# Scheduling of the batch-pipelined decoder layer: lifetime of the scan pools over the final batch, and issue order of the next batch's front stage, delta and spread inside the scan loop

A Trainium2 kernel in Tile, reviewed for correctness before it was run.

## The reference

~~~python
import numpy as np
import jax
import jax.numpy as jnp
def _softmax(x, axis=-1):
    return jax.nn.softmax(x, axis=axis)
def _gelu(x):
    return jax.nn.gelu(x, approximate=True)
def _silu(x):
    return jax.nn.silu(x)
def _sigmoid(x):
    return jax.nn.sigmoid(x)
def _layernorm(x, axis=-1, eps=1e-05):
    m = jnp.mean(x, axis=axis, keepdims=True)
    v = jnp.var(x, axis=axis, keepdims=True)
    return (x - m) / jnp.sqrt(v + eps)
def _scatter_add(tgt, idx, src, axis=0):
    return tgt.at[idx].add(src)
def _segment_sum(src, seg, n):
    return jax.ops.segment_sum(src, seg, n)
kernel_name = 'mk_decoder_preln_d1_seqx_r4_462381'
def setup_inputs(seed: int=0):
    np.random.seed(seed)
    _w = jnp.asarray
    def _rec_inputs():
        import jax
        import jax.numpy as jnp
        _rk = jax.random.key(seed)
        x = -0.000125 + 0.9999 * jax.random.normal(jax.random.fold_in(_rk, 1), (4, 512, 512), jnp.float32)
        _lenS = 512 - jax.random.randint(jax.random.fold_in(_rk, 7), (4,), 0, max(1, 512 // 4) + 1, jnp.int32)
        _lenS2 = 512 - jax.random.randint(jax.random.fold_in(_rk, 8), (4,), 0, max(1, 512 // 4) + 1, jnp.int32)
        fside_BxS2xS2_0 = -3.05549e-07 + 0.0199987 * jax.random.normal(jax.random.fold_in(_rk, 11), (4, 512, 512), jnp.float32)
        _ctx_1024P = jax.random.normal(jax.random.fold_in(_rk, 12), (4, 16, 256), jnp.float32)
        _ctx_1024c = jax.random.dirichlet(jax.random.fold_in(_rk, 512), 0.3 * jnp.ones((16,), jnp.float32), (4, 512))
        _ctx_1024t = jnp.einsum('bsk,bkd->bsd', _ctx_1024c, _ctx_1024P)
        _ctx_1024t = _ctx_1024t * jax.lax.rsqrt(jnp.mean(jnp.square(_ctx_1024t)) + 1e-12) * 0.953939
        ctx_1024 = 6.82029e-06 + 0.0200006 * (_ctx_1024t + 0.3 * jax.random.normal(jax.random.fold_in(_rk, 612), (4, 512, 256), jnp.float32))
        return (x, fside_BxS2xS2_0, ctx_1024)
    x, fside_BxS2xS2_0, ctx_1024 = _rec_inputs()
    def _L0_attn_setup():
        import jax, jax.numpy as jnp
        import numpy as np
        B_, L_, DM, DI, DS, DTR, DC = (1, 512, 512, 1024, 16, 128, 4)
        key = jax.random.key(seed)
        ks = jax.random.split(key, 8)
        s = lambda k, shape, scale: jax.random.normal(k, shape, jnp.float32) * scale
        inp = {'hidden_states': s(ks[0], (B_, L_, DM), 1.0), 'in_proj_weight': s(ks[1], (2 * DI, DM), DM ** (-0.5)), 'conv1d_weight': s(ks[2], (DI, 1, DC), DC ** (-0.5)), 'x_proj_weight': s(ks[3], (DTR + 2 * DS, DI), DI ** (-0.5)), 'dt_proj_weight': s(ks[4], (DI, DTR), DTR ** (-0.5)), 'out_proj_weight': s(ks[5], (DM, DI), DI ** (-0.5))}
        dt = jnp.exp(jax.random.uniform(ks[6], (DI,), jnp.float32) * (np.log(0.1) - np.log(0.001)) + np.log(0.001))
        dt = jnp.clip(dt, 0.0001, None)
        inp['dt_proj_bias'] = dt + jnp.log(-jnp.expm1(-dt))
        inp['A_log'] = jnp.log(jnp.tile(jnp.arange(1, DS + 1, dtype=jnp.float32), (DI, 1)))
        inp['D'] = jnp.ones((DI,), jnp.float32)
        return inp
    _L0_attn_all = _L0_attn_setup()
    _L0_attn_in = {k: v for k, v in _L0_attn_all.items() if k in ('in_proj_weight', 'conv1d_weight', 'x_proj_weight', 'dt_proj_weight', 'dt_proj_bias', 'A_log', 'D', 'out_proj_weight')}
    del _L0_attn_all
    def _L0_xattn_setup():
        import jax, jax.numpy as jnp
        import numpy as np
        EPS = 1e-06
        QMAX = 127.0
        def _smooth_quant_linear(x, w):
            amax_x = jnp.max(jnp.abs(x), axis=0)
            amax_w = jnp.max(jnp.abs(w), axis=0)
            s = jnp.sqrt(jnp.maximum(amax_x, EPS) / jnp.maximum(amax_w, EPS))
            s = jnp.maximum(s, EPS)
            xs = x / s
            ws = w * s
            x_scale = jnp.maximum(jnp.max(jnp.abs(xs), axis=-1, keepdims=True), EPS) / QMAX
            w_scale = jnp.maximum(jnp.max(jnp.abs(ws), axis=-1, keepdims=True), EPS) / QMAX
            x_q = jnp.clip(jnp.round(xs / x_scale), -QMAX, QMAX)
            w_q = jnp.clip(jnp.round(ws / w_scale), -QMAX, QMAX)
            return x_q @ w_q.T * x_scale * w_scale.T
        def _expert_forward(xe, guw, dw):
            h = _smooth_quant_linear(xe, guw)
            gate, up = jnp.split(h, 2, axis=-1)
            a = jax.nn.silu(gate) * up
            return _smooth_quant_linear(a, dw)
        key = jax.random.key(seed)
        k1, k2, k3 = jax.random.split(key, 3)
        E, T, D, I = (8, 512, 512, 256)
        x = jax.random.normal(k1, (E, T, D), dtype=jnp.float32)
        gate_up_weight = jax.random.normal(k2, (E, 2 * I, D), dtype=jnp.float32) * 0.02
        down_weight = jax.random.normal(k3, (E, D, I), dtype=jnp.float32) * 0.02
        return {'x': x, 'gate_up_weight': gate_up_weight, 'down_weight': down_weight}
    _L0_xattn_all = _L0_xattn_setup()
    _L0_xattn_in = {k: v for k, v in _L0_xattn_all.items() if k in ()}
    del _L0_xattn_all
    def _L0_ffn_setup():
        import jax, jax.numpy as jnp
        import numpy as np
        H = 512
        E = 16
        I = 128
        IS = 512
        TOP_K = 2
        B, S = (1, 512)
        key = jax.random.key(seed)
        ks = jax.random.split(key, 9)
        std = 0.02
        return {'hidden_states': jax.random.normal(ks[0], (B, S, H), dtype=jnp.float32), 'gate_w': jax.random.normal(ks[1], (E, H), dtype=jnp.float32) * std, 'w1': jax.random.normal(ks[2], (E, I, H), dtype=jnp.float32) * std, 'w2': jax.random.normal(ks[3], (E, H, I), dtype=jnp.float32) * std, 'w3': jax.random.normal(ks[4], (E, I, H), dtype=jnp.float32) * std, 'ws_gate': jax.random.normal(ks[5], (IS, H), dtype=jnp.float32) * std, 'ws_up': jax.random.normal(ks[6], (IS, H), dtype=jnp.float32) * std, 'ws_down': jax.random.normal(ks[7], (H, IS), dtype=jnp.float32) * std, 'shared_gate_w': jax.random.normal(ks[8], (1, H), dtype=jnp.float32) * std}
    _L0_ffn_all = _L0_ffn_setup()
    _L0_ffn_in = {k: v for k, v in _L0_ffn_all.items() if k in ('gate_w', 'w1', 'w2', 'w3', 'ws_gate', 'ws_up', 'ws_down', 'shared_gate_w')}
    del _L0_ffn_all
    return {'x': x, 'fside_BxS2xS2_0': fside_BxS2xS2_0, 'ctx_1024': ctx_1024, 'L0_attn_in_proj_weight': _L0_attn_in['in_proj_weight'], 'L0_attn_conv1d_weight': _L0_attn_in['conv1d_weight'], 'L0_attn_x_proj_weight': _L0_attn_in['x_proj_weight'], 'L0_attn_dt_proj_weight': _L0_attn_in['dt_proj_weight'], 'L0_attn_dt_proj_bias': _L0_attn_in['dt_proj_bias'], 'L0_attn_A_log': _L0_attn_in['A_log'], 'L0_attn_D': _L0_attn_in['D'], 'L0_attn_out_proj_weight': _L0_attn_in['out_proj_weight'], 'L0_ffn_gate_w': _L0_ffn_in['gate_w'], 'L0_ffn_w1': _L0_ffn_in['w1'], 'L0_ffn_w2': _L0_ffn_in['w2'], 'L0_ffn_w3': _L0_ffn_in['w3'], 'L0_ffn_ws_gate': _L0_ffn_in['ws_gate'], 'L0_ffn_ws_up': _L0_ffn_in['ws_up'], 'L0_ffn_ws_down': _L0_ffn_in['ws_down'], 'L0_ffn_shared_gate_w': _L0_ffn_in['shared_gate_w']}
def reference(x, fside_BxS2xS2_0, ctx_1024, L0_attn_in_proj_weight, L0_attn_conv1d_weight, L0_attn_x_proj_weight, L0_attn_dt_proj_weight, L0_attn_dt_proj_bias, L0_attn_A_log, L0_attn_D, L0_attn_out_proj_weight, L0_ffn_gate_w, L0_ffn_w1, L0_ffn_w2, L0_ffn_w3, L0_ffn_ws_gate, L0_ffn_ws_up, L0_ffn_ws_down, L0_ffn_shared_gate_w):
    import jax
    import jax.numpy as jnp
    def _L0_attn_ref(hidden_states, in_proj_weight, conv1d_weight, x_proj_weight, dt_proj_weight, dt_proj_bias, A_log, D, out_proj_weight):
        import jax, jax.numpy as jnp
        import numpy as np
        B_, L_, DM, DI, DS, DTR, DC = (1, 512, 512, 1024, 16, 128, 4)
        b, l, dm = hidden_states.shape
        di, ds = A_log.shape
        xz = jnp.einsum('ed,bld->bel', in_proj_weight, hidden_states)
        x, z = (xz[:, :di], xz[:, di:])
        x = jax.lax.conv_general_dilated(x, conv1d_weight, window_strides=(1,), padding=[(DC - 1, 0)], dimension_numbers=('NCH', 'OIH', 'NCH'), feature_group_count=di)
        x = jax.nn.silu(x)
        x_dbl = jnp.einsum('pd,bdl->blp', x_proj_weight, x)
        dt, Bc, Cc = jnp.split(x_dbl, [DTR, DTR + ds], axis=-1)
        delta = jnp.einsum('dr,blr->bld', dt_proj_weight, dt) + dt_proj_bias
        delta = jax.nn.softplus(delta)
        A = -jnp.exp(A_log)
        u = jnp.transpose(x, (0, 2, 1))
        def step(h, inputs):
            d_t, B_t, C_t, u_t = inputs
            dA = jnp.exp(d_t[..., None] * A)
            h = h * dA + (d_t * u_t)[..., None] * B_t[:, None, :]
            y = jnp.einsum('bdn,bn->bd', h, C_t)
            return (h, y)
        h0 = jnp.zeros((b, di, ds), hidden_states.dtype)
        xs = (jnp.swapaxes(delta, 0, 1), jnp.swapaxes(Bc, 0, 1), jnp.swapaxes(Cc, 0, 1), jnp.swapaxes(u, 0, 1))
        _, ys = jax.lax.scan(step, h0, xs)
        y = jnp.swapaxes(ys, 0, 1) + u * D
        y = y * jax.nn.silu(jnp.transpose(z, (0, 2, 1)))
        return jnp.einsum('md,bld->blm', out_proj_weight, y)
    def _L0_xattn_ref(x, gate_up_weight, down_weight):
        import jax, jax.numpy as jnp
        import numpy as np
        EPS = 1e-06
        QMAX = 127.0
        def _smooth_quant_linear(x, w):
            amax_x = jnp.max(jnp.abs(x), axis=0)
            amax_w = jnp.max(jnp.abs(w), axis=0)
            s = jnp.sqrt(jnp.maximum(amax_x, EPS) / jnp.maximum(amax_w, EPS))
            s = jnp.maximum(s, EPS)
            xs = x / s
            ws = w * s
            x_scale = jnp.maximum(jnp.max(jnp.abs(xs), axis=-1, keepdims=True), EPS) / QMAX
            w_scale = jnp.maximum(jnp.max(jnp.abs(ws), axis=-1, keepdims=True), EPS) / QMAX
            x_q = jnp.clip(jnp.round(xs / x_scale), -QMAX, QMAX)
            w_q = jnp.clip(jnp.round(ws / w_scale), -QMAX, QMAX)
            return x_q @ w_q.T * x_scale * w_scale.T
        def _expert_forward(xe, guw, dw):
            h = _smooth_quant_linear(xe, guw)
            gate, up = jnp.split(h, 2, axis=-1)
            a = jax.nn.silu(gate) * up
            return _smooth_quant_linear(a, dw)
        return jax.vmap(_expert_forward)(x, gate_up_weight, down_weight)
    def _L0_ffn_ref(hidden_states, gate_w, w1, w2, w3, ws_gate, ws_up, ws_down, shared_gate_w):
        import jax, jax.numpy as jnp
        import numpy as np
        H = 512
        E = 16
        I = 128
        IS = 512
        TOP_K = 2
        B, S = (1, 512)
        b, s, h = hidden_states.shape
        x = hidden_states.reshape(-1, h)
        T = x.shape[0]
        router_logits = x @ gate_w.T
        routing = jax.nn.softmax(router_logits.astype(jnp.float32), axis=-1)
        topw, sel = jax.lax.top_k(routing, TOP_K)
        topw = topw / jnp.sum(topw, axis=-1, keepdims=True)
        topw = topw.astype(x.dtype)
        combine = jnp.zeros((T, E), dtype=x.dtype).at[jnp.arange(T)[:, None], sel].set(topw)
        hmid = jax.nn.silu(jnp.einsum('th,eih->tei', x, w1)) * jnp.einsum('th,eih->tei', x, w3)
        hmid = hmid * combine[:, :, None]
        moe_out = jnp.einsum('tei,ehi->th', hmid, w2)
        shared = jax.nn.silu(x @ ws_gate.T) * (x @ ws_up.T) @ ws_down.T
        shared = jax.nn.sigmoid(x @ shared_gate_w.T) * shared
        return (moe_out + shared).reshape(b, s, h)
    x = x + _L0_attn_ref(_layernorm(x, axis=-1), L0_attn_in_proj_weight, L0_attn_conv1d_weight, L0_attn_x_proj_weight, L0_attn_dt_proj_weight, L0_attn_dt_proj_bias, L0_attn_A_log, L0_attn_D, L0_attn_out_proj_weight)
    x = x + _L0_xattn_ref(_layernorm(x, axis=-1), fside_BxS2xS2_0, ctx_1024)
    x = x + _L0_ffn_ref(_layernorm(x, axis=-1), L0_ffn_gate_w, L0_ffn_w1, L0_ffn_w2, L0_ffn_w3, L0_ffn_ws_gate, L0_ffn_ws_up, L0_ffn_ws_down, L0_ffn_shared_gate_w)
    return x
_drawn_inputs = setup_inputs
def setup_inputs(seed=0):
    import zlib
    import numpy as np
    out = dict(_drawn_inputs(seed))
    spreads = {'L0_attn_D': (1.0, 0.2)}
    factors = {'L0_ffn_gate_w': 3.908,
     'L0_ffn_w1': 3.723,
     'L0_ffn_w2': 3.655,
     'L0_ffn_w3': 3.647,
     'L0_ffn_shared_gate_w': 38.807,
     'L0_ffn_ws_gate': 2.945,
     'L0_ffn_ws_up': 2.902,
     'L0_ffn_ws_down': 2.892}
    for name, (base, spread) in spreads.items():
        noise = np.random.default_rng([zlib.crc32(name.encode()), seed]).standard_normal(out[name].shape)
        drawn = base * np.exp(spread * noise) if base else spread * noise
        out[name] = jnp.asarray(drawn.astype(out[name].dtype))
    for name, factor in factors.items():
        out[name] = (out[name] * factor).astype(out[name].dtype)
    return out
~~~

## The kernel before

This version deadlocked:

~~~text
DeadlockException: Deadlock detected!
  line 720, in kernel: with tile.TileContext(nc) as tc:
~~~

~~~python
from contextlib import ExitStack
import concourse.bass as bass
import concourse.tile as tile
from concourse import mybir
from concourse.masks import make_identity
from concourse._compat import with_exitstack
F32 = mybir.dt.float32
BF16 = mybir.dt.bfloat16
U32 = mybir.dt.uint32
AF = mybir.ActivationFunctionType
ALU = mybir.AluOpType
AX = mybir.AxisListType
PSUM = bass.MemoryType.PSUM
DRAM = bass.MemoryType.DRAM
P = 128
B = 4
L = 512
DM = 512
NT = L // P
NK = DM // P
DI = 1024
NC = DI // P
DS = 16
DTR = 128
DC = 4
CH = 32
NJ = P // CH
NQ = DI // CH
NQC = P // CH
NG = DS // NJ
NP = 2
NU = NG * NQC // NP
STOP = 1e30
I2 = 256
E = 16
NE = 20
W2 = NK * 2 * P
EPS_LN = 1e-5
EPS_Q = 1e-6
QMAX = 127.0
MAGIC = 12582912.0
class Kernel:
    def __init__(self, ctx, tc, args):
        self.tc, self.nc = tc, tc.nc
        for name, ap in args.items():
            setattr(self, name, ap)
        nc = self.nc
        self.const = const = ctx.enter_context(tc.tile_pool(name="const", bufs=1))
        self.dram = ctx.enter_context(tc.tile_pool(name="dram", bufs=1, space=DRAM))
        self.small = ctx.enter_context(tc.tile_pool(name="small", bufs=2))
        self.ident = const.tile([P, P], F32, name="ident")
        make_identity(nc, self.ident)
        self.identb = const.tile([P, P], BF16, name="identb")
        nc.vector.tensor_copy(self.identb, self.ident)
        self.half = const.tile([P, 4], F32, name="half")
        nc.gpsimd.memset(self.half, 0.5)
        self.mhalf = const.tile([P, 4], F32, name="mhalf")
        nc.gpsimd.memset(self.mhalf, -0.5)
        self.sel = const.tile([P, CH], F32, name="sel")
        nc.gpsimd.memset(self.sel, 1.0)
        nc.gpsimd.affine_select(self.sel, self.sel, [[-NJ, CH]], ALU.is_ge, 0.0, base=0, channel_multiplier=1)
        nc.gpsimd.affine_select(self.sel, self.sel, [[NJ, CH]], ALU.is_ge, 0.0, base=NJ - 1, channel_multiplier=-1)
        T = B * NT
        self.idf = const.tile([P, T, 2], F32, name="idf")
        self.topw = const.tile([P, T, 2], F32, name="topw")
        self.x1 = self.dram.tile([T, P, DM], F32, name="x1")
        self.x2 = self.dram.tile([T, P, DM], F32, name="x2")
        self.x3 = self.dram.tile([T, P, DM], F32, name="x3")
        self.xn_d = self.dram.tile([B * L, DM], F32, name="xn_d")
        self.gz_d = self.dram.tile([B * NC, P, L], F32, name="gz_d")
        self.rows_d = self.dram.tile([B, 2 * DS, L], F32, name="rows_d")
    def mm(self, shape, dtype, name):
        return self.ps.tile(shape, dtype, name=name, tag="mm", bufs=3)
    def layernorm(self, out, x):
        nc, small = self.nc, self.small
        stats = small.tile([P, 6], F32, name="ln_stats")
        mv = small.tile([P, 2], F32, name="ln_mv")
        rstd = small.tile([P, 1], F32, name="ln_rstd")
        nc.vector.bn_stats(stats, x)
        nc.vector.bn_aggr(mv, stats)
        nc.vector.tensor_scalar_add(rstd, mv[:, 1:2], EPS_LN)
        nc.gpsimd.tensor_tensor(rstd, rstd, self.mhalf[:, 0:1], ALU.pow)
        nc.vector.tensor_scalar(out, x, mv[:, 0:1], rstd, ALU.subtract, ALU.mult)
    def transposed(self, out, x, n, copy):
        tp = self.mm([P, n, P], F32, "tp")
        for k in range(n):
            self.nc.tensor.transpose(tp[:, k, :], x[:, k * P : (k + 1) * P], self.ident)
        copy(out, tp)
    def front(self, b):
        nc, sb = self.nc, self.sb
        st = self.state[b] = {"u": [], "rep": {}, "bc": {}}
        xnT = sb.tile([P, NK, L], F32, name="xnT", bufs=1)
        for t in range(NT):
            xin = sb.tile([P, DM], F32, name="xin", bufs=2)
            nc.sync.dma_start(xin, self.x[b, t * P : (t + 1) * P, :])
            self.layernorm(xin, xin)
            self.transposed(xnT[:, :, t * P : (t + 1) * P], xin, NK, nc.scalar.copy)
            yield
        for c in range(NC):
            pj = self.in_proj(xnT, c)
            u = sb.tile([P, L], F32, name="u", bufs=16)
            cw = self.convw_sb
            nc.scalar.activation(u, pj, AF.Copy, scale=cw[:, c, DC - 1 : DC])
            for j in range(1, DC):
                nc.vector.scalar_tensor_tensor(
                    u[:, j:], pj[:, : L - j], cw[:, c, DC - 1 - j : DC - j], u[:, j:], ALU.mult, ALU.add
                )
            yield
            pz = self.in_proj(xnT, NC + c)
            nc.scalar.activation(u, u, AF.Silu)
            gz = sb.tile([P, L], F32, name="gz", bufs=2)
            nc.scalar.activation(gz, pz, AF.Silu)
            nc.sync.dma_start(self.gz_d[b * NC + c], gz)
            st["u"].append(u)
            yield
        pdt = self.mm([P, L], F32, "pdt")
        for c in range(NC):
            nc.tensor.matmul(pdt, self.wx_sb[:, c, 0:DTR], st["u"][c], start=(c == 0), stop=(c == NC - 1))
        dt = sb.tile([P, L], F32, name="dt", bufs=1)
        nc.scalar.copy(dt, pdt)
        st["dt"] = dt
        yield
        pbc = self.mm([P, L], F32, "pbc")
        for c in range(NC):
            nc.tensor.matmul(
                pbc[: 2 * DS], self.wx_sb[:, c, DTR:], st["u"][c], start=(c == 0), stop=(c == NC - 1)
            )
        rows = sb.tile([2 * DS, L], F32, name="rows", bufs=1)
        nc.scalar.copy(rows, pbc[: 2 * DS])
        nc.sync.dma_start(self.rows_d[b], rows)
        yield
    def in_proj(self, xnT, c):
        nc = self.nc
        win = self.sb.tile([P, NK, P], F32, name="win", bufs=3)
        nc.sync.dma_start(win, self.win[c])
        pj = self.mm([P, L], F32, "pj")
        for k in range(NK):
            nc.tensor.matmul(pj, win[:, k, :], xnT[:, k, :], start=(k == 0), stop=(k == NK - 1))
        return pj
    def scan_bc(self, b, g):
        for s in range(2):
            t = self.sb.tile([P, L], F32, name=f"bc{s}{g}", bufs=1)
            src = self.rows_d[b, s * DS : (s + 1) * DS, :].rearrange("(j g) l -> g j l", j=NJ)[g]
            self.nc.sync.dma_start(t, src.unsqueeze(0).to_broadcast([CH, NJ, L]))
            self.state[b]["bc"][s, g] = t
    def delta(self, b, c):
        nc, sb, st = self.nc, self.sb, self.state[b]
        pd = self.mm([P, L], F32, "pd")
        nc.tensor.matmul(pd, self.wdt_sb[:, c * P : (c + 1) * P], st["dt"], start=True, stop=True)
        bias = self.bdt_sb[:, c : c + 1]
        e = sb.tile([P, L], F32, name="sp_e", bufs=1)
        w = sb.tile([P, L], F32, name="sp_w", bufs=1)
        r = sb.tile([P, L], F32, name="sp_r", bufs=1)
        dd = sb.tile([P, 2, L], F32, name="dd", bufs=2)
        delta, du = dd[:, 0, :], dd[:, 1, :]
        nc.scalar.activation(e, pd, AF.Abs, bias=bias)
        nc.scalar.activation(r, pd, AF.Relu, bias=bias)
        yield
        nc.scalar.activation(e, e, AF.Exp, scale=-1.0)
        nc.scalar.activation(w, e, AF.Copy, bias=1.0)
        nc.scalar.activation(delta, w, AF.Copy, bias=-1.0)
        yield
        nc.scalar.activation(w, w, AF.Ln)
        nc.gpsimd.tensor_sub(e, e, delta)
        nc.gpsimd.tensor_add(e, e, r)
        yield
        nc.gpsimd.tensor_add(delta, e, w)
        nc.gpsimd.tensor_mul(du, delta, st["u"][c])
        nc.gpsimd.memset(delta[:, 0:1], STOP)
        st["dd"] = dd
        yield
    def spread(self, b, c, p):
        st = self.state[b]
        if p == 0:
            st["rep"][c] = []
        rep = self.sb.tile([P, NP, 2, L], F32, name="rep", bufs=3)
        for i in range(NP):
            q = p * NP + i
            self.nc.sync.dma_start(
                rep[:, i], st["dd"][q * CH : (q + 1) * CH].unsqueeze(1).to_broadcast([CH, NJ, 2, L])
            )
        st["rep"][c].append(rep)
    def unit(self, b, c, n):
        nc, sb, st = self.nc, self.sb, self.state[b]
        g, p = divmod(n, NQC // NP)
        if n == 0:
            st["py"] = self.ps.tile([P, L], F32, name="py", bufs=1)
        if p == 0:
            st["h"] = []
        rep = st["rep"][c][p]
        da = self.ps.tile([P, NP, L], F32, name="da", bufs=2)
        for i in range(NP):
            q = c * NQC + p * NP + i
            nc.scalar.activation(da[:, i, :], rep[:, i, 0, :], AF.Exp, scale=self.a_sb[:, q, g : g + 1])
        bu = sb.tile([P, NP, L], F32, name="bu", bufs=2)
        nc.gpsimd.tensor_mul(bu, st["bc"][0, g].unsqueeze(1).to_broadcast([P, NP, L]), rep[:, :, 1, :])
        daf = da.rearrange("p j l -> p (j l)")
        nc.vector.tensor_tensor_scan(daf, daf, bu.rearrange("p j l -> p (j l)"), 0.0, ALU.mult, ALU.add)
        h = sb.tile([P, NP, L], F32, name="h", bufs=4)
        nc.vector.tensor_mul(h, da, st["bc"][1, g].unsqueeze(1).to_broadcast([P, NP, L]))
        st["h"].append(h)
        py = st["py"]
        if len(st["h"]) == NQC // NP:
            for q in range(NQC):
                nc.tensor.matmul(
                    py[q * CH : (q + 1) * CH, :],
                    self.sel,
                    st["h"][q // NP][:, q % NP, :],
                    start=(g == 0),
                    stop=(g == NG - 1),
                )
        if n == NU - 1:
            u = st["u"][c]
            gz = sb.tile([P, L], F32, name="gzl", bufs=2)
            nc.sync.dma_start(gz, self.gz_d[b * NC + c])
            nc.vector.scalar_tensor_tensor(u, u, self.dskip_sb[:, c : c + 1], py, ALU.mult, ALU.add)
            nc.gpsimd.tensor_mul(u, u, gz)
    def back(self, b):
        nc, tc, st = self.nc, self.tc, self.state[b]
        with ExitStack() as outer:
            keep = outer.enter_context(tc.tile_pool(name=f"keep{b}", bufs=1, reuse_waits="tile"))
            xn = keep.tile([P, NT, DM], F32, name="xn")
            with tc.tile_pool(name=f"out{b}", bufs=2, reuse_waits="tile") as sb:
                wout = sb.tile([P, NC, DM], F32, name="wout", bufs=1)
                nc.sync.dma_start(wout, self.wout)
                for t in range(NT):
                    xr = sb.tile([P, DM], F32, name="xr")
                    nc.sync.dma_start(xr, self.x[b, t * P : (t + 1) * P, :])
                    po = self.mm([P, DM], F32, "po")
                    for c in range(NC):
                        nc.tensor.matmul(
                            po, st["u"][c][:, t * P : (t + 1) * P], wout[:, c, :], start=(c == 0), stop=(c == NC - 1)
                        )
                    nc.vector.tensor_add(xr, xr, po)
                    nc.sync.dma_start(self.x1[b * NT + t], xr)
                    self.layernorm(xn[:, t, :], xr)
                    yield
            with tc.tile_pool(name=f"quant{b}", bufs=2, reuse_waits="tile") as sb:
                a = sb.tile([P, NT, I2], F32, name="a", bufs=1)
                def gated(ts):
                    hs = []
                    for t, ph, xsc, wsc in ts:
                        h = sb.tile([P, DM], F32, name="hq", bufs=4)
                        nc.vector.scalar_tensor_tensor(h, ph, xsc, wsc, ALU.mult, ALU.mult)
                        hs.append(h)
                        yield
                    for h in hs:
                        nc.scalar.activation(h[:, :I2], h[:, :I2], AF.Silu)
                    for t, h in enumerate(hs):
                        nc.gpsimd.tensor_mul(a[:, t, :], h[:, :I2], h[:, I2:])
                    yield
                def added(ts):
                    for t, ph, xsc, wsc in ts:
                        h = sb.tile([P, DM], F32, name="hq", bufs=4)
                        nc.vector.scalar_tensor_tensor(h, ph, xsc, wsc, ALU.mult, ALU.mult)
                        xr = sb.tile([P, DM], F32, name="xr2")
                        nc.sync.dma_start(xr, self.x1[b * NT + t])
                        nc.gpsimd.tensor_add(xr, xr, h)
                        nc.sync.dma_start(self.x2[b * NT + t], xr)
                        yield
                yield from self.quant_linear(sb, xn, self.fside[b], self.fsideT[b], DM, gated)
                yield from self.quant_linear(sb, a, self.ctxw[b], self.ctxwT[b], I2, added)
        yield from self.moe_front(b)
    def quant_linear(self, sb, x, w, wT, width, take):
        nc, small = self.nc, self.small
        nk = width // P
        amw = small.tile([P, NK], F32, name="amw")[:, :nk]
        amx = small.tile([P, NK], F32, name="amx")[:, :nk]
        for k in range(nk):
            wt = sb.tile([P, DM], F32, name="wt")
            nc.sync.dma_start(wt, wT[k * P : (k + 1) * P, :])
            nc.vector.tensor_reduce(amw[:, k : k + 1], wt, AX.X, ALU.max, apply_absolute_value=True)
            tp = self.mm([P, NT, P], F32, "tp")
            for t in range(NT):
                nc.tensor.transpose(tp[:, t, :], x[:, t, k * P : (k + 1) * P], self.ident)
            nc.vector.tensor_reduce(
                amx[:, k : k + 1], tp.rearrange("p t q -> p (t q)"), AX.X, ALU.max, apply_absolute_value=True
            )
            yield
        s = small.tile([P, NK], F32, name="s")[:, :nk]
        rs = small.tile([P, NK], F32, name="rs")[:, :nk]
        nc.vector.tensor_scalar_max(amx, amx, EPS_Q)
        nc.vector.tensor_scalar_max(amw, amw, EPS_Q)
        nc.vector.reciprocal(amw, amw)
        nc.vector.tensor_mul(s, amx, amw)
        nc.gpsimd.tensor_tensor(s, s, self.half[:, :nk], ALU.pow)
        nc.vector.tensor_scalar_max(s, s, EPS_Q)
        nc.vector.reciprocal(rs, s)
        def row(cols, name):
            n = len(cols)
            ps = self.mm([P, n, P], F32, "ps_" + name)
            for j, col in enumerate(cols):
                nc.tensor.matmul(ps[:, j, :], col.to_broadcast([P, P]), self.ident, start=True, stop=True)
            out = sb.tile([P, L], F32, name=name, tag="row", bufs=3)[:, : n * P]
            nc.scalar.copy(out, ps.rearrange("p j q -> p (j q)"))
            return out
        def scale(sc, rsc):
            nc.vector.tensor_scalar(sc, sc, EPS_Q, 1.0 / QMAX, ALU.max, ALU.mult)
            nc.vector.reciprocal(rsc, sc)
        def rounded(out, v):
            nc.vector.tensor_scalar(v, v, MAGIC - QMAX, MAGIC + QMAX, ALU.max, ALU.min)
            nc.scalar.activation(out, v, AF.Copy, bias=-MAGIC)
        s_row = row([s[:, k : k + 1] for k in range(nk)], "s_row")
        rs_row = row([rs[:, k : k + 1] for k in range(nk)], "rs_row")
        yield
        wsc = small.tile([P, 4], F32, name="wsc")
        rwsc = small.tile([P, 4], F32, name="rwsc")
        for o in range(4):
            fw = sb.tile([P, DM], F32, name="fw")[:, :width]
            nc.sync.dma_start(fw, w[o * P : (o + 1) * P, :])
            nc.gpsimd.tensor_mul(fw, fw, s_row)
            nc.vector.tensor_reduce(wsc[:, o : o + 1], fw, AX.X, ALU.max, apply_absolute_value=True)
            if o % 2:
                yield
        scale(wsc, rwsc)
        xsc = small.tile([P, NT], F32, name="xsc")
        rxsc = small.tile([P, NT], F32, name="rxsc")
        for t in range(NT):
            nc.gpsimd.tensor_mul(x[:, t, :], x[:, t, :], rs_row)
            nc.vector.tensor_reduce(xsc[:, t : t + 1], x[:, t, :], AX.X, ALU.max, apply_absolute_value=True)
            if t % 2:
                yield
        scale(xsc, rxsc)
        rwsc_row = row([rwsc[:, o : o + 1] for o in range(4)], "rwsc_row")
        yield
        wqT = sb.tile([P, NK, DM], BF16, name="wqT", bufs=1)[:, :nk, :]
        for k in range(nk):
            wt = sb.tile([P, DM], F32, name="wt")
            nc.sync.dma_start(wt, wT[k * P : (k + 1) * P, :])
            nc.vector.scalar_tensor_tensor(wt, wt, s[:, k : k + 1], rwsc_row, ALU.mult, ALU.mult)
            nc.scalar.activation(wt, wt, AF.Copy, bias=MAGIC)
            rounded(wqT[:, k, :], wt)
            if k % 2:
                yield
        wsc_row = row([wsc[:, o : o + 1] for o in range(4)], "wsc_row")
        xqT = sb.tile([P, NK, L], BF16, name="xqT", bufs=1)[:, :nk, :]
        for t in range(NT):
            nc.scalar.activation(x[:, t, :], x[:, t, :], AF.Copy, scale=rxsc[:, t : t + 1], bias=MAGIC)
            xq = sb.tile([P, DM], BF16, name="xq")[:, :width]
            rounded(xq, x[:, t, :])
            tb = self.mm([P, nk, P], BF16, "tb")
            for k in range(nk):
                nc.tensor.transpose(tb[:, k, :], xq[:, k * P : (k + 1) * P], self.identb)
            nc.scalar.copy(xqT[:, :, t * P : (t + 1) * P], tb)
            yield
        def products():
            for t in range(NT):
                ph = self.mm([P, DM], F32, "ph")
                for k in range(nk):
                    nc.tensor.matmul(
                        ph, xqT[:, k, t * P : (t + 1) * P], wqT[:, k, :], start=(k == 0), stop=(k == nk - 1)
                    )
                yield t, ph, xsc[:, t : t + 1], wsc_row
        yield from take(products())
    def moe_front(self, b):
        nc, tc = self.nc, self.tc
        with tc.tile_pool(name=f"moe{b}", bufs=2, reuse_waits="tile") as sb:
            gate = sb.tile([P, NK, E + 1], F32, name="gate", bufs=1)
            nc.sync.dma_start(gate, self.gatew)
            xnT = sb.tile([P, NK, L], F32, name="xnT3", bufs=1)
            for t in range(NT):
                xr = sb.tile([P, DM], F32, name="xr3")
                nc.sync.dma_start(xr, self.x2[b * NT + t])
                self.layernorm(xr, xr)
                nc.sync.dma_start(self.xn_d[b * L + t * P : b * L + (t + 1) * P, :], xr)
                self.transposed(xnT[:, :, t * P : (t + 1) * P], xr, NK, nc.scalar.copy)
                yield
            w2 = sb.tile([P, NE - E, DM], F32, name="ws2", bufs=1)
            nc.sync.dma_start(w2, self.wexp[E * P :, W2:].rearrange("(e p) d -> p e d", p=P))
            sg = yield from self.route(sb, b, xnT, gate)
            hs = []
            for e in range(NE - E):
                w = sb.tile([P, W2], F32, name="ws13")
                nc.sync.dma_start(w, self.wexp[(E + e) * P : (E + e + 1) * P, :W2])
                h = sb.tile([P, L], F32, name="hsh", bufs=4)
                pg = self.mm([P, L], F32, "pg")
                for k in range(NK):
                    o = 2 * k * P
                    nc.tensor.matmul(pg, w[:, o : o + P], xnT[:, k, :], start=(k == 0), stop=(k == NK - 1))
                nc.scalar.activation(h, pg, AF.Silu)
                yield
                pu = self.mm([P, L], F32, "pu")
                for k in range(NK):
                    o = (2 * k + 1) * P
                    nc.tensor.matmul(pu, w[:, o : o + P], xnT[:, k, :], start=(k == 0), stop=(k == NK - 1))
                nc.vector.tensor_mul(h, h, pu)
                hs.append(h)
                yield
            for t in range(NT):
                acc = self.mm([P, DM], F32, "acc")
                for e, h in enumerate(hs):
                    nc.tensor.matmul(
                        acc, h[:, t * P : (t + 1) * P], w2[:, e, :], start=(e == 0), stop=(e == NE - E - 1)
                    )
                xr = sb.tile([P, DM], F32, name="xr3")
                nc.sync.dma_start(xr, self.x2[b * NT + t])
                nc.vector.scalar_tensor_tensor(xr, acc, sg[:, t : t + 1], xr, ALU.mult, ALU.add)
                nc.sync.dma_start(self.x3[b * NT + t], xr)
                yield
    def route(self, sb, b, xnT, gate):
        nc = self.nc
        pl = self.mm([P, NT, P], F32, "pl")
        for t in range(NT):
            for k in range(NK):
                nc.tensor.matmul(
                    pl[:, t, : E + 1],
                    xnT[:, k, t * P : (t + 1) * P],
                    gate[:, k, :],
                    start=(k == 0),
                    stop=(k == NK - 1),
                )
        lg = sb.tile([P, NT, E + 1], F32, name="lg")
        nc.vector.tensor_copy(lg, pl[:, :, : E + 1])
        yield
        sg = sb.tile([P, NT], F32, name="sg")
        nc.scalar.activation(sg, lg[:, :, E], AF.Sigmoid)
        m = sb.tile([P, NT], F32, name="rt_m")
        nc.vector.tensor_reduce(m, lg[:, :, :E], AX.X, ALU.max, negate=True)
        p = sb.tile([P, NT, E], F32, name="rt_p")
        nc.vector.tensor_add(p, lg[:, :, :E], m.unsqueeze(2).to_broadcast([P, NT, E]))
        nc.scalar.activation(p, p, AF.Exp)
        nc.vector.tensor_reduce(m, p, AX.X, ALU.add)
        nc.vector.reciprocal(m, m)
        nc.vector.tensor_mul(p, p, m.unsqueeze(2).to_broadcast([P, NT, E]))
        top = sb.tile([P, NT, 8], F32, name="rt_top")
        idx = sb.tile([P, NT, 8], U32, name="rt_idx")
        for t in range(NT):
            nc.vector.max(top[:, t, :], p[:, t, :])
            nc.vector.max_index(idx[:, t, :], top[:, t, :], p[:, t, :])
        nc.vector.tensor_copy(self.idf[:, b * NT : (b + 1) * NT, :], idx[:, :, 0:2])
        nc.vector.tensor_add(m, top[:, :, 0], top[:, :, 1])
        nc.vector.reciprocal(m, m)
        nc.vector.tensor_mul(
            self.topw[:, b * NT : (b + 1) * NT, :], top[:, :, 0:2], m.unsqueeze(2).to_broadcast([P, NT, 2])
        )
        yield
        return sg
    def experts(self, t0, T):
        nc, tc = self.nc, self.tc
        NS = 2 * T + E - 1
        with ExitStack() as ctx:
            wp = ctx.enter_context(tc.tile_pool(name=f"list{t0}", bufs=1, reuse_waits="tile"))
            pos = wp.tile([P, T, 2], U32, name="pos")
            tok = wp.tile([P, NS], U32, name="tok")
            wrow = wp.tile([P, NS], U32, name="wrow")
            with tc.tile_pool(name=f"sort{t0}", bufs=1, reuse_waits="tile") as sb:
                yield from self.sort(sb, t0, T, pos, tok, wrow)
            y_d = self.dram.tile([NS * P, DM], F32, name=f"y_d{t0}")
            sb = ctx.enter_context(tc.tile_pool(name=f"tiles{t0}", bufs=2, reuse_waits="tile"))
            for s in range(NS):
                yield from self.expert_tile(sb, s, tok, wrow, y_d)
            for t in range(T):
                xr = sb.tile([P, DM], F32, name="xr4")
                nc.sync.dma_start(xr, self.x3[t0 + t])
                for i in range(2):
                    y = sb.tile([P, DM], F32, name="yg")
                    nc.gpsimd.indirect_dma_start(
                        out=y,
                        out_offset=None,
                        in_=y_d,
                        in_offset=bass.IndirectOffsetOnAxis(ap=pos[:, t, i : i + 1], axis=0),
                    )
                    nc.vector.scalar_tensor_tensor(xr, y, self.topw[:, t0 + t, i : i + 1], xr, ALU.mult, ALU.add)
                b, r = divmod(t0 + t, NT)
                nc.sync.dma_start(self.out[b, r * P : (r + 1) * P, :], xr)
                yield
    def sort(self, sb, t0, T, pos, tok, wrow):
        nc = self.nc
        NS = 2 * T + E - 1
        def iota(name, pattern, base, mult):
            n = 1
            for _, size in pattern:
                n *= size
            t = sb.tile([P, n], F32, name=name)
            nc.gpsimd.iota(
                t, pattern=pattern, base=base, channel_multiplier=mult, allow_small_or_imprecise_dtypes=True
            )
            return t
        iota_e = iota("iota_e", [[1, E]], 0, 0)
        iota_p = iota("iota_p", [[1, P]], 0, 0)
        iota_s = iota("iota_s", [[1, NS]], 0, 0)
        tokf = iota("tokf", [[P, T]], t0 * P, 1)
        lane = iota("lane", [[0, 1]], 0, 1)
        lower = sb.tile([P, P], F32, name="lower")
        nc.gpsimd.memset(lower, 1.0)
        nc.gpsimd.affine_select(lower, lower, [[1, P]], ALU.is_gt, 0.0, base=0, channel_multiplier=-1)
        ones = sb.tile([P, P], F32, name="ones")
        nc.gpsimd.memset(ones, 1.0)
        keep = sb.tile([P, E, T], F32, name="keep")
        nc.gpsimd.memset(keep, 1.0)
        nc.gpsimd.memset(keep[:, :, 0:1], 0.0)
        mk = [sb.tile([P, T, E], F32, name=f"mk{i}") for i in range(2)]
        for i in range(2):
            nc.vector.tensor_tensor(
                mk[i],
                iota_e.unsqueeze(1).to_broadcast([P, T, E]),
                self.idf[:, t0 : t0 + T, i : i + 1].to_broadcast([P, T, E]),
                ALU.is_equal,
            )
        both = sb.tile([P, T, E], F32, name="both")
        nc.vector.tensor_add(both, mk[0], mk[1])
        yield
        flat = both.rearrange("p t e -> p (t e)")
        pr = self.mm([P, 2, T, E], F32, "pr")
        nc.tensor.matmul(pr[:, 0].rearrange("p t e -> p (t e)"), lower, flat, start=True, stop=True)
        nc.tensor.matmul(pr[:, 1].rearrange("p t e -> p (t e)"), ones, flat, start=True, stop=True)
        early = sb.tile([P, T, E], F32, name="early")
        nc.vector.tensor_copy(early, pr[:, 0])
        tot = sb.tile([P, E, T], F32, name="tot")
        nc.vector.tensor_copy(tot, pr[:, 1].rearrange("p t e -> p e t"))
        run = sb.tile([P, E, T], F32, name="run")
        nc.vector.tensor_tensor_scan(
            run.rearrange("p e t -> p (e t)"),
            keep.rearrange("p e t -> p (e t)"),
            tot.rearrange("p e t -> p (e t)"),
            0.0,
            ALU.mult,
            ALU.add,
        )
        yield
        n = sb.tile([P, E], F32, name="n_tiles")
        nc.vector.tensor_scalar(n, run[:, :, T - 1], (P - 1) / 2.0, 1.0 / P, ALU.add, ALU.mult)
        nc.vector.tensor_scalar(n, n, MAGIC, -MAGIC, ALU.add, ALU.add)
        end = sb.tile([P, E], F32, name="end")
        nc.vector.tensor_tensor_scan(end, ones[:, :E], n, 0.0, ALU.mult, ALU.add)
        first = sb.tile([P, E], F32, name="first")
        nc.vector.tensor_sub(first, end, n)
        nc.vector.tensor_scalar_mul(first, first, float(P))
        past = sb.tile([P, NS, E], F32, name="past")
        nc.vector.tensor_tensor(
            past,
            iota_s.unsqueeze(2).to_broadcast([P, NS, E]),
            end.unsqueeze(1).to_broadcast([P, NS, E]),
            ALU.is_ge,
        )
        ex = sb.tile([P, NS], F32, name="ex")
        nc.vector.tensor_reduce(ex, past, AX.X, ALU.add)
        nc.vector.tensor_scalar(ex, ex, float(E - 1), float(P), ALU.min, ALU.mult)
        nc.vector.tensor_scalar_add(ex, ex, lane)
        nc.vector.tensor_copy(wrow, ex)
        yield
        nc.vector.tensor_sub(run, run, tot)
        nc.vector.tensor_add(run, run, first.unsqueeze(2).to_broadcast([P, E, T]))
        nc.vector.tensor_add(early, early, run.rearrange("p e t -> p t e"))
        posf = sb.tile([P, T, 2], F32, name="posf")
        for i in range(2):
            nc.vector.tensor_mul(mk[i], mk[i], early)
            nc.vector.tensor_reduce(posf[:, :, i], mk[i], AX.X, ALU.add)
        nc.vector.tensor_copy(pos, posf)
        sl = sb.tile([P, T, 2], F32, name="sl")
        nc.vector.tensor_scalar(sl, posf, -(P - 1) / 2.0, 1.0 / P, ALU.add, ALU.mult)
        nc.vector.tensor_scalar(sl, sl, MAGIC, -MAGIC, ALU.add, ALU.add)
        rm = sb.tile([P, T, 2], F32, name="rm")
        nc.vector.scalar_tensor_tensor(rm, sl, -float(P), posf, ALU.mult, ALU.add)
        yield
        pk = self.mm([P, NS], F32, "pk")
        for t in range(T):
            for i in range(2):
                at_r = sb.tile([P, P], F32, name="at_r", bufs=2)
                nc.vector.tensor_scalar(at_r, iota_p, rm[:, t, i : i + 1], None, ALU.is_equal)
                at_s = sb.tile([P, NS], F32, name="at_s", bufs=2)
                nc.vector.tensor_scalar(
                    at_s, iota_s, sl[:, t, i : i + 1], tokf[:, t : t + 1], ALU.is_equal, ALU.mult
                )
                nc.tensor.matmul(pk, at_r, at_s, start=(t + i == 0), stop=(t == T - 1 and i == 1))
        nc.vector.tensor_copy(tok, pk)
        yield
    def expert_tile(self, sb, s, tok, wrow, y_d):
        nc = self.nc
        xs = sb.tile([P, DM], F32, name="xs", bufs=3)
        nc.gpsimd.indirect_dma_start(
            out=xs,
            out_offset=None,
            in_=self.xn_d,
            in_offset=bass.IndirectOffsetOnAxis(ap=tok[:, s : s + 1], axis=0),
        )
        w = sb.tile([P, W2 + DM], F32, name="wx", bufs=3)
        nc.gpsimd.indirect_dma_start(
            out=w,
            out_offset=None,
            in_=self.wexp,
            in_offset=bass.IndirectOffsetOnAxis(ap=wrow[:, s : s + 1], axis=0),
        )
        xT = sb.tile([P, NK, P], F32, name="xT")
        self.transposed(xT, xs, NK, nc.vector.tensor_copy)
        yield
        ph = self.mm([P, 2 * P], F32, "phs")
        for k in range(NK):
            nc.tensor.matmul(
                ph, xT[:, k, :], w[:, 2 * k * P : 2 * (k + 1) * P], start=(k == 0), stop=(k == NK - 1)
            )
        h = sb.tile([P, P], F32, name="hs")
        nc.scalar.activation(h, ph[:, :P], AF.Silu)
        nc.vector.tensor_mul(h, h, ph[:, P:])
        yield
        hT = sb.tile([P, 1, P], F32, name="hT")
        self.transposed(hT, h, 1, nc.scalar.copy)
        py = self.mm([P, DM], F32, "pys")
        nc.tensor.matmul(py, hT[:, 0, :], w[:, W2:], start=True, stop=True)
        y = sb.tile([P, DM], F32, name="ys", bufs=3)
        nc.scalar.copy(y, py)
        nc.sync.dma_start(y_d[s * P : (s + 1) * P, :], y)
        yield
    def run(self, ctx):
        nc, tc = self.nc, self.tc
        self.state = {}
        self.ps = ctx.enter_context(tc.tile_pool(name="ps", bufs=1, space=PSUM))
        with ExitStack() as scan:
            w = scan.enter_context(tc.tile_pool(name="w1", bufs=1))
            self.sb = scan.enter_context(tc.tile_pool(name="sb1", bufs=2))
            self.convw_sb = w.tile([P, NC, DC], F32, name="convw_sb")
            nc.sync.dma_start(self.convw_sb, self.convw)
            self.bdt_sb = w.tile([P, NC], F32, name="bdt_sb")
            nc.sync.dma_start(self.bdt_sb, self.bdt)
            self.dskip_sb = w.tile([P, NC], F32, name="dskip_sb")
            nc.sync.dma_start(self.dskip_sb, self.dskip)
            self.a_sb = w.tile([P, NQ, NG], F32, name="a_sb")
            nc.sync.dma_start(self.a_sb, self.alog)
            self.wx_sb = w.tile([P, NC, DTR + 2 * DS], F32, name="wx_sb")
            self.wdt_sb = w.tile([P, DI], F32, name="wdt_sb")
            front = self.front(0)
            for i, _ in enumerate(front):
                if i == NT:
                    nc.sync.dma_start(self.wx_sb, self.wx)
                    nc.sync.dma_start(self.wdt_sb, self.wdt)
            nc.scalar.activation(self.a_sb, self.a_sb, AF.Exp)
            nc.vector.tensor_scalar(self.a_sb, self.a_sb, -1.0, -1e-27, ALU.mult, ALU.min)
            for g in range(NG):
                self.scan_bc(0, g)
            for _ in self.delta(0, 0):
                pass
            for p in range(NQC // NP):
                self.spread(0, 0, p)
            for b in range(B):
                self.scan_batch(b)
        for _ in self.last():
            pass
    def beside(self, b):
        if b > 0:
            yield from self.back(b - 1)
        if b == B - 1:
            yield from self.experts(0, (B - 1) * NT)
    def last(self):
        yield from self.back(B - 1)
        yield from self.experts((B - 1) * NT, NT)
    def scan_batch(self, b):
        front = self.front(b + 1) if b + 1 < B else iter(())
        beside = self.beside(b)
        steps = PULL[b]
        done = 0
        for c in range(NC):
            nb, ncx = (b, c + 1) if c + 1 < NC else (b + 1, 0)
            delta = None
            for n in range(NU):
                i = c * NU + n
                self.unit(b, c, n)
                if b + 1 < B:
                    if c == NC - 1 and n % (NQC // NP) == NQC // NP - 1:
                        self.scan_bc(b + 1, n // (NQC // NP))
                    if c >= 1 and i % 2 == 0:
                        next(front, None)
                if nb < B:
                    if n == 0:
                        delta = self.delta(nb, ncx)
                    if n < 4:
                        next(delta)
                    if n == 4:
                        next(delta, None)
                        self.spread(nb, ncx, 0)
                    if n == NU - 2:
                        self.spread(nb, ncx, 1)
                while done < (i + 1) * steps // (NC * NU):
                    next(beside, None)
                    done += 1
        left = sum(1 for _ in front)
        assert not left, left
        self.left = getattr(self, "left", []) + [sum(1 for _ in beside)]
        if DEBUG: print("left", self.left)
PULL = [0, 70, 70, 220]
DEBUG = True
@with_exitstack
def decoder_layer(ctx: ExitStack, tc: tile.TileContext, args):
    Kernel(ctx, tc, args).run(ctx)
def _laid_out(i):
    import numpy as np
    ins = {}
    ins["x"] = i["x"]
    ins["win"] = i["L0_attn_in_proj_weight"].reshape(2 * NC, P, NK, P).transpose(0, 3, 2, 1)
    ins["convw"] = i["L0_attn_conv1d_weight"].reshape(NC, P, DC).transpose(1, 0, 2)
    ins["wx"] = i["L0_attn_x_proj_weight"].reshape(DTR + 2 * DS, NC, P).transpose(2, 1, 0)
    ins["wdt"] = i["L0_attn_dt_proj_weight"].T
    ins["bdt"] = i["L0_attn_dt_proj_bias"].reshape(NC, P).T
    ins["alog"] = i["L0_attn_A_log"].reshape(NQ, CH, NJ, NG).transpose(1, 2, 0, 3).reshape(P, NQ, NG)
    ins["dskip"] = i["L0_attn_D"].reshape(NC, P).T
    ins["wout"] = i["L0_attn_out_proj_weight"].reshape(DM, NC, P).transpose(2, 1, 0)
    ins["fside"] = i["fside_BxS2xS2_0"]
    ins["fsideT"] = i["fside_BxS2xS2_0"].transpose(0, 2, 1)
    ins["ctxw"] = i["ctx_1024"]
    ins["ctxwT"] = i["ctx_1024"].transpose(0, 2, 1)
    gate = np.concatenate([i["L0_ffn_gate_w"], i["L0_ffn_shared_gate_w"]])
    ins["gatew"] = gate.reshape(E + 1, NK, P).transpose(2, 1, 0)
    w1 = np.concatenate([i["L0_ffn_w1"], i["L0_ffn_ws_gate"].reshape(NE - E, P, DM)])
    w3 = np.concatenate([i["L0_ffn_w3"], i["L0_ffn_ws_up"].reshape(NE - E, P, DM)])
    w13 = np.stack([w1, w3], 1).reshape(NE, 2, P, NK, P).transpose(0, 4, 3, 1, 2).reshape(NE, P, NK * 2 * P)
    down = i["L0_ffn_ws_down"].T.reshape(NE - E, P, DM)
    w2 = np.concatenate([i["L0_ffn_w2"].transpose(0, 2, 1), down])
    ins["wexp"] = np.concatenate([w13, w2], 2).reshape(NE * P, NK * 2 * P + DM)
    return {name: np.ascontiguousarray(a) for name, a in ins.items()}
def kernel(**inputs):
    import numpy as np
    import concourse.bacc as bacc
    from concourse.bass_utils import run_bass_kernel_spmd
    ins = _laid_out({name: np.asarray(a) for name, a in inputs.items()})
    nc = bacc.Bacc("TRN2", target_bir_lowering=False, num_devices=1)
    args = {
        name: nc.dram_tensor(f"in_{name}", a.shape, mybir.dt.from_np(a.dtype), kind="ExternalInput").ap()
        for name, a in ins.items()
    }
    args["out"] = nc.dram_tensor("out_0", (B, L, DM), F32, kind="ExternalOutput").ap()
    with tile.TileContext(nc) as tc:
        decoder_layer(tc, args)
    r = run_bass_kernel_spmd(nc, [{f"in_{name}": a for name, a in ins.items()}], core_ids=[0])
    return r.results[0]["out_0"]
~~~

## The change

The kernel pipelines four batches: while batch b is scanned, the front stage of batch b+1 and the back stage of batch b-1 are fed in as generators between scan units. This version runs the last back stage and the last expert pass while the scan pools are still open, since the back stage reads the `u` tiles kept there. Within each scan unit it now issues the next chunk's delta and spread first, and then the next batch's `scan_bc` and front step. Single-buffered tiles of the current batch then get their last reads before the next batch claims the slot.

~~~diff
--- before.py
+++ after.py
@@ -632,10 +632,10 @@
             for p in range(NQC // NP):
                 self.spread(0, 0, p)
             for b in range(B):
                 self.scan_batch(b)
-        for _ in self.last():
-            pass
+            for _ in self.last():
+                pass
     def beside(self, b):
         if b > 0:
             yield from self.back(b - 1)
         if b == B - 1:
@@ -653,13 +653,8 @@
             delta = None
             for n in range(NU):
                 i = c * NU + n
                 self.unit(b, c, n)
-                if b + 1 < B:
-                    if c == NC - 1 and n % (NQC // NP) == NQC // NP - 1:
-                        self.scan_bc(b + 1, n // (NQC // NP))
-                    if c >= 1 and i % 2 == 0:
-                        next(front, None)
                 if nb < B:
                     if n == 0:
                         delta = self.delta(nb, ncx)
                     if n < 4:
@@ -668,8 +663,13 @@
                         next(delta, None)
                         self.spread(nb, ncx, 0)
                     if n == NU - 2:
                         self.spread(nb, ncx, 1)
+                if b + 1 < B:
+                    if c == NC - 1 and n % (NQC // NP) == NQC // NP - 1:
+                        self.scan_bc(b + 1, n // (NQC // NP))
+                    if c >= 1 and i % 2 == 0:
+                        next(front, None)
                 while done < (i + 1) * steps // (NC * NU):
                     next(beside, None)
                     done += 1
         left = sum(1 for _ in front)
~~~

## The check

The check is the build for the chip, then a run in the instruction-level simulator with its race detector on. The run must end, and the outputs must be finite and agree with the reference within bounds. The ways it can end:

A. it passes
B. a data race: two accesses to the same memory (SBUF, PSUM or DRAM) that nothing orders, a PSUM bank conflict among them
C. a semaphore race: a wait that different increments can meet, or an increment or clear that is not ordered with a wait and can change what the wait sees
D. deadlock or hang: instructions wait on each other for ever, whether the build finds the cycle, the simulator stops, or the run times out
E. NaN or inf turns up in an output or on the way
F. wrong values: finite, but they differ from the reference by more than the check allows
G. a read of memory that was never written or still holds another tile's data, or an access out of bounds
H. the build refuses the kernel: no space, an operand or instruction that the hardware rules do not allow, or a check of the builder such as low-precision accumulation
I. the chip stops the program with an error

## The review, before the run

**Method.** Tiles of one tag take slots in code order. A slot deadlock within a tag of this unrolled code therefore needs a tile whose first write stands in code before, or in the same instruction as, a last access to each of the `bufs` tiles holding its tag. Each tag is checked against that.

**`dt`, bufs=1 (least trusted place).** `front` has 4 + 16 + 1 + 1 = 22 yields. It is advanced at even i from 8, so step k falls at i = 8 + 2(k-1). Step 21 writes `nc.scalar.copy(dt, pdt)` at i = 48, which is c=6, n=0. At that same unit `delta(b, 7)` takes its first step and reads `st["dt"]` of batch b. The old order put the new write before that last read, which is a cycle. Now `next(delta)` comes first, so the slot is free. There is no slack, but the order is right.

**`u`, bufs=16.** Batch b+1 writes its first `u` at i=16. The `u` tiles of b-1 are last read by the `po` matmuls, the first four steps of `back`. With `PULL` = 70 over 64 units these are done by i=3. At most 16 are live.

**`u` in the final batch.** `back(3)` reads `st["u"]`. Previously `sb1` had closed, and `wout` or `xn` could be placed over tiles still to be read. Now `last()` runs inside the `ExitStack`.

**Other scan tags.**
- `rep`, bufs=3: `spread(...,0)` at n=4 is the third live tile. `spread(...,1)` follows unit 6, the last reader of `rep[c][0]`. Safe.
- `dd`, bufs=2: written at n=1, and the older tile's last spread was at n=6 of the previous chunk.
- `bc{s}{g}`, bufs=1: reloaded after unit n=2g+1, the last reader of g. `rows_d` is written at i=50 and first read at i=57.
- `xnT`, `sp_e`, `sp_w`, `sp_r`, `rows`, `py`: the previous tile is finished before the next first write.
- `delta(b+1, 0)` runs at i≥56, after `dt` and all `u` of b+1 (i≤48).

**PSUM.** `mm` takes 3 banks, `py` 1, `da` 2×2, which is 8. No generator yields while an `mm` tile still has reads pending; `products` yields `ph`, and both consumers read it before their own yield. The four `py` groups open together lie in different 32-partition quadrants. The Trainium skill's PSUM page says the clear covers only the written quadrants of a bank, so they do not disturb each other.

**Back and expert tags.** `row` has four uses over three slots, with `s_row` dead before `wsc_row`. `hq` and `hsh` hold four each with bufs=4. `wqT` and `xqT` are finished before the second quant pass. `back` has 60 steps, under 70; with 134 for `experts(0,12)` the sum is 194, under 220.

**SBUF.** `sb1` is 140 KiB, `w1` about 10, constants and small about 2. The peak beside them is `keep` 8 + `quant` 40, about 200 KiB. That is under the roughly 208 KiB usable given in the Trainium skill's SBUF page. Running `last()` inside adds no new peak, because batches 1 to 3 already need it.

**DRAM.** `experts(0,12)` gathers from `xn_d` before batch 3's rows exist, but its token ids stay at or below 1535. Padding slots point at row 0. Every row of `y_d` is written. Tile orders the later `xn_d` writes after the gathers.

**Numerics.**
- `STOP` 1e30 times a ≤ -1 gives exp = 0, which resets the scan at both segment starts. `du` is formed before the memset.
- Softplus uses ln(1+e) plus its rounding correction.
- State order j*NG+g agrees between `alog` and the `rows_d` rearrange.
- Tile counts by (cnt+63.5)/128 round correctly at 0, 1 and 128.
- Quantised products stay under 2^24, so accumulation is exact. Rounding flips and near-tied routing remain a small risk.

**Residual doubt.** The previous version never got past scheduling, so nothing shown demonstrates the values or the absence of races. Pool reuse under `reuse_waits="tile"` also rests on the framework.

A 67%, B 4%, C 1%, D 11%, E 2%, F 7%, G 3%, H 4%, I 1%.

Forecast: A

## The result

The version passed the check.

## Why

The earlier build stopped with "Deadlock detected!"; this one builds, runs and agrees with the reference. The two versions differ in two places: where `last()` runs, and the order inside a scan unit. No run has only one of them, so the runs do not say which of the two cured the deadlock.

**The `u` tiles of batch 3.** They live in `sb1`. `back(3)` reads them in `po, st["u"][c][:, t * P : (t + 1) * P], wout[:, c, :]`. In the earlier version `with ExitStack() as scan` had ended before `last()`, so `keep3` and `out3` could be placed over the closed pools.

In code order the load `nc.sync.dma_start(wout, self.wout)` comes first and the `po` matmuls after it. If `wout` lay on a `u` tile, the load would wait for that tile's release. The release would wait for the `po` matmuls, and those read `wout`. That is a closed cycle. No address is printed, so the overlap itself is not shown. Now the loop over `self.last()` is indented into the block, and `sb1` is open for every read of `u`.

**The single `dt` slot.** Front step k falls at i = 8 + 2(k-1). Step 21 issues `nc.scalar.copy(dt, pdt)`, so i = 48, which is c = 6, n = 0. The same unit starts `delta(b, 7)`, whose matmul is the last reader of the old `st["dt"]`. Now `next(delta)` comes first in code and `next(front, None)` after it, so the slot's wait is on earlier work only.

In the earlier order the new write stood first and waited on a reader later in code. That alone need not be a cycle. The late matmul needs one of three `mm` slots, `pdt` holds one, and nothing printed makes the matmul wait for the copy. It is a fragile order; whether it took part in the deadlock is not settled.

**`u` in the steady state.** The first new `u` of batch b+1 comes at front step 5, i = 16. The four `po` steps of `back(b - 1)` are pulled by i = 3, since 4 × 70 // 64 = 4. Sixteen slots suffice. A much smaller `PULL` would put the new write before the old reads in code (not run).

**`rep` and `bc`.** `self.spread(nb, ncx, 1)` stands after unit 6, the last reader of `rep[c][0]`, so three slots carry the fourth tile. `scan_bc(b + 1, g)` stands after unit 2g + 1, the last reader of group g. Moving `scan_bc` ahead of `self.unit(b, c, n)` would put the reload before that read (not run).

**Space.** `sb1` counts to 140 KiB, `w1` to about 10, and `keep` plus `quant` to 48. Keeping the scan pools open for `last()` costs nothing beyond what batches 1 to 3 already need, and the build accepted it.

**PSUM.** Three `mm` banks, one for `py` and four for `da` make eight, with no spare.

**Values.** `STOP` resets the scan at each segment start: the rate in `a_sb` is clamped to at most -1e-27 and is near -1 or below in the data, so the exponent at `STOP` is about -1000 or below and the factor is 0. The pass confirms values for the checked inputs only; near-tied routing and rounding at .5 on other seeds are not settled.

## On a chip

No chip run is shown. The Trainium skill's "ScalarE: Activation LUTs" page measures `Exp` off by up to 165 ULP, so near-tied experts and quantisation rounding, which the code decides by exact comparison and by `MAGIC`, could fall differently from the reference. The simulator pass also says nothing about how fast this interleaving runs.

## The review in hindsight

The forecast was right. Two steps decided it: counting front step 21 to i = 48 and finding that `delta(b, 7)` now reads the old `dt` first, and seeing that `last()` now runs while `sb1` is open. Both changed places were found and closed with lines of code, and the slot counts for `u`, `rep`, `dd` and `bc` hold.

One step claims too much: "The old order put the new write before that last read, which is a cycle." A first write that stands before the holder's last read does not by itself make a slot deadlock. The late reader must also be stuck behind the waiter, and the review traced no such chain. The `pd` matmul needs `wdt_sb`, the old `dt` and an `mm` slot, taken in code order after `pdt`, and nothing printed makes it wait for the copy.

The more complete candidate was in the review's other paragraph, "`wout` or `xn` could be placed over tiles still to be read". There the `po` matmul reads both the tile that waits and the tile that holds, so an overlap of `wout` with `u` closes the cycle. The review stopped before drawing that out. Neither point affects the verdict, since both orders are safe now.

## What to carry to other kernels

When a pool is closed while later code still reads its tiles, look for an instruction that reads both an old tile and a new tile that may take its place: if the new tile does take that place, the pair closes a cycle. When generators are interleaved, count the trip at which each single-buffered tile is written again and check that the last read of the old one stands earlier in code. A write placed before that read is a warning, and becomes a deadlock only if the reader cannot proceed without the writer. If a fix makes two changes at once, a pass does not say which one mattered.
